# A change to a kernel

A Trainium2 kernel in raw Bass. Each change is traced through the code before it is run; then its result is given, and at the end why.

## The inputs

From the reference program:

~~~python
kernel_name = 'mk_adj_resnorm_d1_adj_r2_44ead8'
_drawn_inputs = setup_inputs
def setup_inputs(seed: int=0):
    np.random.seed(seed)
    _w = jnp.asarray
    def _rec_inputs():
        import jax
        import jax.numpy as jnp
        _gk = jax.random.key(seed)
        x = -1.394e-06 + 0.9999 * jax.random.normal(jax.random.fold_in(_gk, 1), (4096, 256), jnp.float32)
        _a = jax.random.bernoulli(jax.random.fold_in(_gk, 2), 0.000976562, (4096, 4096))
        _a = jnp.logical_or(_a, jnp.swapaxes(_a, -1, -2))
        _a = jnp.logical_or(_a, jnp.eye(4096, dtype=bool))
        adj = _a
        return (x, adj)
    x, adj = _rec_inputs()
    def _L0_gnn_setup():
        import jax, jax.numpy as jnp
        import numpy as np
        import math
        N = 4096
        D_IN = 256
        LOCAL_D = 256
        GLOBAL_D = 256
        key = jax.random.key(seed)
        ks = jax.random.split(key, 16)
        s = 1.0 / math.sqrt(D_IN)
        adj = jax.random.bernoulli(ks[0], 0.01, (N, N))
        adj = adj | jnp.eye(N, dtype=bool)
        return {'adj_matrix': adj, 'x': jax.random.normal(ks[1], (N, D_IN), jnp.float32), 'masked_x': jax.random.normal(ks[2], (N, D_IN), jnp.float32), 'Wlq': jax.random.normal(ks[3], (D_IN, LOCAL_D), jnp.float32) * s, 'Wlk': jax.random.normal(ks[4], (D_IN, LOCAL_D), jnp.float32) * s, 'Wlv': jax.random.normal(ks[5], (D_IN, D_IN), jnp.float32) * s, 'blv': jax.random.normal(ks[6], (D_IN,), jnp.float32) * 0.01, 'Wgq': jax.random.normal(ks[7], (D_IN, GLOBAL_D), jnp.float32) * s, 'Wgk': jax.random.normal(ks[8], (D_IN, GLOBAL_D), jnp.float32) * s, 'Wgv': jax.random.normal(ks[9], (D_IN, D_IN), jnp.float32) * s, 'bgv': jax.random.normal(ks[10], (D_IN,), jnp.float32) * 0.01, 'Wes': jax.random.normal(ks[11], (D_IN, 1), jnp.float32) * s, 'Wev': jax.random.normal(ks[12], (D_IN, D_IN), jnp.float32) * s, 'bev': jax.random.normal(ks[13], (D_IN,), jnp.float32) * 0.01}
    _L0_gnn_all = _L0_gnn_setup()
    _L0_gnn_in = {k: v for k, v in _L0_gnn_all.items() if k in ('masked_x', 'Wlq', 'Wlk', 'Wlv', 'blv', 'Wgq', 'Wgk', 'Wgv', 'bgv', 'Wes', 'Wev', 'bev')}
    del _L0_gnn_all
    return {'x': x, 'adj': adj, 'L0_gnn_masked_x': _L0_gnn_in['masked_x'], 'L0_gnn_Wlq': _L0_gnn_in['Wlq'], 'L0_gnn_Wlk': _L0_gnn_in['Wlk'], 'L0_gnn_Wlv': _L0_gnn_in['Wlv'], 'L0_gnn_blv': _L0_gnn_in['blv'], 'L0_gnn_Wgq': _L0_gnn_in['Wgq'], 'L0_gnn_Wgk': _L0_gnn_in['Wgk'], 'L0_gnn_Wgv': _L0_gnn_in['Wgv'], 'L0_gnn_bgv': _L0_gnn_in['bgv'], 'L0_gnn_Wes': _L0_gnn_in['Wes'], 'L0_gnn_Wev': _L0_gnn_in['Wev'], 'L0_gnn_bev': _L0_gnn_in['bev']}
def setup_inputs(seed=0):
    import zlib
    import numpy as np
    out = dict(_drawn_inputs(seed))
    spreads = {}
    factors = {'L0_gnn_blv': 8.0,
     'L0_gnn_Wgq': 8.0,
     'L0_gnn_Wgk': 8.0,
     'L0_gnn_Wgv': 50.544,
     'L0_gnn_bgv': 64.0,
     'L0_gnn_bev': 64.0}
    for name, (base, spread) in spreads.items():
        noise = np.random.default_rng([zlib.crc32(name.encode()), seed]).standard_normal(out[name].shape)
        drawn = base * np.exp(spread * noise) if base else spread * noise
        out[name] = jnp.asarray(drawn.astype(out[name].dtype))
    for name, factor in factors.items():
        out[name] = (out[name] * factor).astype(out[name].dtype)
    return out
~~~

## The kernel

This version passes the check below. Parts that the changes do not touch are left out, as marked.

~~~python
import concourse.bass as bass
from concourse import mybir
from concourse.alu_op_type import AluOpType as ALU
from contextlib import ExitStack
FP32 = mybir.dt.float32
F32R = mybir.dt.float32r
U8 = mybir.dt.uint8
ACT = mybir.ActivationFunctionType
AX = mybir.AxisListType.X
RMAX = bass.bass_isa.ReduceOp.max
P = 128
N = 4096
D = 256
DC = D // P
KT = N // P
QB = 256
NB = N // QB
QT = QB // P
GK = 4
GW = GK * QB
GB = KT // GK
CG = GB // 2
NG = NB * GB
VW = D + 2
EW = D + 2
OW = D + 3
LAG_SHIFT = 5
LAG_LOW = 6
LAG_PV = 7
LW = 512
NL = N // LW
SCALE = 1.0 / 16.0
MASKED = -1e9
EPS = 1e-5
def started(v):
    return not isinstance(v, int) or v > 0
def held_apart(eng, count, passed):
    if not isinstance(count, int):
        eng.sem_inc(passed, 1)
def build(nc, x, xT, mxT, mx, mask, w, out):
    ctx = ExitStack()
    with ctx:
        def sb(name, shape, dt, to=ctx):
            return to.enter_context(nc.sbuf_tensor(name, shape, dt))
        def pb(name, shape, to=ctx):
            return to.enter_context(nc.psum_tensor(name, shape, FP32))
        def sem(name):
            return ctx.enter_context(nc.semaphore(name))
        q_dram = nc.dram_tensor("queries", (NB, P, DC, QB), FP32, kind="Internal").ap()
        e_dram = nc.dram_tensor("self_values", (NB, P, QT, EW), FP32, kind="Internal").ap()
# ... lines 51 to 56 left out
        consts = sb("consts", [P, 4], FP32)
# ... lines 58 to 66 left out
def prologue(nc, sb, pb, sem, xT, mxT, w, mask, q_dram, e_dram, k_hi, k_lo, v_hi, v_lo, g_val, one, consts,
             q_raw, q_in, mask_in, q_loaded, q_hi_done, q_split, mask_loaded):
    WARM = 5
    XS = 4
    own = ExitStack()
    with own:
# ... lines 73 to 103 left out
        LB = LW // QB
# ... lines 105 to 120 left out
        VP = LW // P // 2
        VT = KT // 2
        LT = LW // P
        HL = NL // 2
        def pieces(eng, body):
            body(0, 0)
            body(1, 1)
            with eng.Fori(1, HL) as u:
                body(2 * u, 0)
                body(2 * u + 1, 1)
        def inner(i):
            return not isinstance(i, int) or i >= 0
        block = own.enter_context(nc.Block())
        @block.sync
        def _(sp):
            rows = "(c p) n -> p c n"
            xs = xT.rearrange("(c p) (l n) -> p l c n", p=P, n=LW)
            ms = mxT.rearrange("(c p) (l n) -> p l c n", p=P, n=LW)
            def wide(name):
                return w[name].rearrange("(a n) -> a n", a=1).broadcast_to([P, D])
            def square(name):
                return w[name].rearrange(rows, p=P)
            weights = {0: [(blv[:], wide("blv"), blv_in)],
                       1: [(wlq[:], square("WlqT"), lqk_in), (wlk[:], square("WlkT"), lqk_in)],
                       3: [(wgk[:], square("Wgk"), global_in), (wgq[:], square("WgqT"), global_in)],
                       4: [(wgv[:], square("Wgv"), global_in), (wev[:, :, 0:D], square("Wev"), self_in)],
                       5: [(bgv[:], wide("bgv"), global_in), (wev[:, 0, D:D + 1], w["Wes"][0:P, :], self_in),
                           (wev[:, 1, D:D + 1], w["Wes"][P:D, :], self_in), (bev[:, 0:D], wide("bev"), self_in)]}
            for i in range(NL):
                if i == XS:
                    sp.wait_ge(first_low, DC)
                if i > XS:
                    sp.wait_ge(key_lo, DC * (i - XS))
                sp.dma_start(stage[:, i % XS], xs[:, i]).then_inc(x_staged[i % XS], 16)
                for to, array, done in weights.get(i, []):
                    sp.dma_start(to, array).then_inc(done, 16)
            def load_m(i, h):
                if inner(i - 2):
                    sp.wait_ge(m_lo_done, i - 1)
                    held_apart(sp, i, sp_aside)
                else:
                    sp.wait_ge(key_lo, DC * (NL - XS + h))
                sp.dma_start(stage[:, h], ms[:, bass.ds(i, 1)].squeeze(1)).then_inc(m_staged[h], 16)
            def store(i):
                for n in range(2):
                    sp.wait_ge(q_taken, DC * i + n + 1)
                    held_apart(sp, i, sp_aside)
                    sp.dma_start(q_dram[bass.ds(LB * i, LB), :, n].rearrange("b p n -> p b n"),
                                 q_out[:, n].rearrange("p (b n) -> p b n", n=QB)).then_inc(q_stored[n], 16)
                    sp.wait_ge(e_done, LT * i + QT * (n + 1))
                    held_apart(sp, i, sp_aside)
                    sp.dma_start(e_dram[bass.ds(LB * i + n, 1)].squeeze(0), e_out[:, QT * n:QT * (n + 1)]).then_inc(e_stored[n], 16)
            load_m(0, 0)
            load_m(1, 1)
            with sp.Fori(1, HL) as u:
                for h in range(2):
                    load_m(2 * u + h, h)
                    store(2 * u - 2 + h)
            for n in range(2):
                sp.wait_ge(q_stored[n], 16 * (NL - 2))
            sp.dma_start(q_raw[:], q_dram[0]).then_inc(q_loaded, 16)
            sp.dma_start(mask_in[:, 0], mask[0, 0]).then_inc(mask_loaded[0], 16)
            sp.dma_start(mask_in[:, 1], mask[0, 1]).then_inc(mask_loaded[1], 16)
            for i in range(NL - 2, NL):
                store(i)
        @block.scalar
        def _(act):
            rows = "(c p) n -> p c n"
            act.dma_start(wlv[:], w["Wlv"].rearrange(rows, p=P)).then_inc(wlv_in, 16)
            def keys_high(i):
                act.wait_ge(x_staged[i % XS], 16 * (i // XS + 1))
                for c in range(DC):
                    nc.scalar.activation(k_hi[:, c, LW * i:LW * (i + 1)], stage[:, i % XS, c], ACT.Copy,
                                         accum_out=x_sum[:, c, i:i + 1]).then_inc(key_hi, 1)
            def values_high(i):
                for n in range(VP):
                    t = VP * i + n
                    act.wait_ge(v_added, t + 1)
                    nc.scalar.activation(v_hi[:, 2 * t:2 * t + 2, 0:D], v_raw[:, n], ACT.Copy).then_inc(v_hi_done, 1)
            keys_high(0)
            act.wait_ge(wlv_in, 16)
            nc.scalar.activation(wlv_hi[:], wlv[:], ACT.Copy).then_inc(wlv_split, 1)
            for i in range(1, NL):
                keys_high(i)
                if i >= 2:
                    values_high(i - 2)
            values_high(NL - 2)
            act.wait_ge(mm_made, 1)
            nc.scalar.activation(mm_hi[:], m_ps[:], ACT.Copy, scale=SCALE).then_inc(mm_hi_done, 1)
            def rows_high(i, h):
                act.wait_ge(m_staged[h], 8 * (i - h) + 16)
                if inner(i - 2):
                    act.wait_ge(e_made, LT * (i - 1))
                nc.scalar.activation(m_hi[h][:], stage[:, h], ACT.Copy).then_inc(m_hi_done, 1)
            def take_queries(i, c, before=True):
                act.wait_ge(q_made, DC * i + c + 1)
                if before:
                    act.wait_ge(q_stored[c], 16 * i)
                nc.scalar.activation(q_out[:, c], q_ps[:, c], ACT.Copy).then_inc(q_taken, 1)
            rows_high(0, 0)
            values_high(NL - 1)
            act.wait_ge(g_score_in, 1)
            act.wait_ge(self_in, 64)
            nc.scalar.activation(wev_hi[:], wev[:], ACT.Copy).then_inc(wev_split, 1)
            act.wait_ge(g_val_made, 1)
            rows_high(1, 1)
            for i in range(2):
                for c in range(DC):
                    take_queries(i, c, i > 0)
                rows_high(i + 2, i)
            with act.Fori(1, HL - 1) as u:
                for h in range(2):
                    for c in range(DC):
                        take_queries(2 * u + h, c)
                    rows_high(2 * u + 2 + h, h)
            for c in range(DC):
                take_queries(NL - 2, c)
            act.wait_ge(q_loaded, 16)
            nc.scalar.activation(q_in[:, 0, 0], q_raw[:], ACT.Copy).then_inc(q_hi_done, 1)
            for c in range(DC):
                take_queries(NL - 1, c)
        @block.gpsimd
        def _(pool):
            nc.gpsimd.memset(one[:], 1.0).then_inc(tidy, 1)
            nc.gpsimd.memset(consts[:, 0:2], -0.5).then_inc(tidy, 1)
            nc.gpsimd.memset(consts[:, 2:4], 1.0).then_inc(tidy, 1)
            nc.gpsimd.memset(bev[:, D:EW], 0.0).then_inc(tidy, 1)
            for i in range(1, NL):
                for c in range(DC):
                    pool.wait_ge(key_hi, DC * i + c + 1)
                    at = slice(LW * i, LW * (i + 1))
                    nc.gpsimd.tensor_tensor(k_lo[:, c, at], stage[:, i % XS, c], k_hi[:, c, at], ALU.subtract).then_inc(key_lo, 1)
        @block.vector
        def _(dve):
            nc.vector.memset(zeros[:], 0.0).then_inc(zeros_made, 1)
            dve.wait_ge(tidy, 4)
            nc.vector.tensor_copy(v_hi[:, :, D:VW], one[:, 0:2].unsqueeze(1).broadcast_to([P, KT, 2])).then_inc(tidy, 1)
            for c in range(DC):
                dve.wait_ge(key_hi, c + 1)
# ... lines 260 to 263 left out
            def add_bias(t, n):
                dve.wait_ge(v_made, t + 1)
                if inner(t - VP):
                    dve.wait_ge(v_hi_done, t - VP + 1)
                    dve.wait_ge(v_lo_done, t - VP + 1)
                nc.vector.tensor_tensor(v_raw[:, n], v_ps[:, n], blv[:].unsqueeze(1).broadcast_to([P, 2, D]),
                                        ALU.add).then_inc(v_added, 1)
            def values_low(t, n):
                dve.wait_ge(v_added, t + 1)
                dve.wait_ge(v_hi_done, t + 1)
                at = slice(2 * t, 2 * t + 2)
                nc.vector.tensor_tensor(v_lo[:, at], v_raw[:, n], v_hi[:, at, 0:D], ALU.subtract).then_inc(v_lo_done, 1)
            def body(i):
                for n in range(VP):
                    t = VP * i + n
                    add_bias(t, n)
                    if inner(t - 1):
                        values_low(t - 1, (n - 1) % VP)
            def rows_low(i, h):
                dve.wait_ge(m_hi_done, i + 1)
                if inner(i - 2):
                    dve.wait_ge(e_made, LT * (i - 1))
                nc.vector.tensor_tensor(m_lo[h][:], stage[:, h], m_hi[h][:], ALU.subtract).then_inc(m_lo_done, 1)
# ... lines 287 to 289 left out
            dve.wait_ge(key_hi, DC * NL)
            nc.vector.tensor_reduce(x_bar[:], x_sum[:], AX, ALU.add).then_inc(mean_made, 1)
            dve.wait_ge(mean_made, 1)
            nc.vector.tensor_scalar(x_bar[:], x_bar[:], 1.0 / N, None, ALU.mult).then_inc(mean_made, 1)
            dve.wait_ge(mean_made, 2)
            nc.vector.tensor_copy(x_wide[:], x_bar[:].unsqueeze(2).broadcast_to([P, DC, P])).then_inc(mean_made, 1)
            body(NL - 2)
            dve.wait_ge(mm_hi_done, 1)
# ... lines 298 to 314 left out
            dve.wait_ge(global_in, 64)
            nc.vector.tensor_tensor(g_val[:], g_ps[:, 16:16 + D], bgv[:], ALU.add).then_inc(g_val_done, 1)
            rows_low(1, 1)
            def self_bias(i, before=True):
                for t in range(LT):
                    dve.wait_ge(e_made, LT * i + t + 1)
                    if before and t % QT == 0:
                        dve.wait_ge(e_stored[t // QT], 16 * i)
                    nc.vector.tensor_tensor(e_out[:, t], e_ps[:, t % 2, 0:EW], bev[:], ALU.add).then_inc(e_done, 1)
            self_bias(0, False)
            rows_low(2, 0)
# ... lines 326 to 336 left out
        def _(pe):
            def product(out, hi, lo, rhs_hi, rhs_lo):
                steps = [(c, a, b) for c in range(DC) for a, b in ((hi, rhs_hi), (hi, rhs_lo), (lo, rhs_hi))]
                for n, (c, a, b) in enumerate(steps):
                    last = nc.tensor.matmul(out, a(c), b(c), start=(n == 0), stop=(n == len(steps) - 1))
                return last
            def values(i, n):
                t = VP * i + n
                if n == 0:
                    pe.wait_ge(*((key_lo, DC * i) if i else (first_low, DC)))
                if inner(t - 2):
                    pe.wait_ge(v_added, t - 1)
                for k in range(2):
                    at = slice((2 * t + k) * P, (2 * t + k + 1) * P)
                    last = product(v_ps[:, n, k], lambda c: k_hi[:, c, at], lambda c: k_lo[:, c, at],
                                   lambda c: wlv_hi[:, c], lambda c: wlv_lo[:, c])
                last.then_inc(v_made, 1)
            def body(i, h):
                for n in range(VP):
                    values(i, n)
# ... lines 357 to 390 left out
            def queries(i, h, j):
                if j == 0:
                    pe.wait_ge(m_hi_done, i + 1)
                    pe.wait_ge(m_lo_done, i + 1)
                if inner(i - 1):
                    pe.wait_ge(q_taken, DC * (i - 1) + j + 1)
                at = slice(P * j, P * (j + 1))
                product(q_ps[:, j], lambda c: mm_hi[:, c, at], lambda c: mm_lo[:, c, at],
                        lambda c: m_hi[h][:, c], lambda c: m_lo[h][:, c]).then_inc(q_made, 1)
            def self_values(i, h, t):
                at = slice(P * t, P * (t + 1))
                if inner(i - 1) or t >= 2:
                    pe.wait_ge(e_done, LT * i + t - 1)
                product(e_ps[:, t % 2, 0:EW], lambda c: m_hi[h][:, c, at], lambda c: m_lo[h][:, c, at],
                        lambda c: wev_hi[:, c], lambda c: wev_lo[:, c]).then_inc(e_made, 1)
            def body(i, h):
                for j in range(DC):
                    queries(i, h, j)
                    if not inner(i - 1) and j == 0:
                        pe.wait_ge(wev_split, 2)
                    for t in range(2 * j, 2 * j + 2):
                        self_values(i, h, t)
            pieces(pe, body)
    return [(done, 16 * NL) for done in q_stored + e_stored]
def attention(nc, sb, pb, sem, x, mx, mask, out, q_dram, e_dram, k_hi, k_lo, v_hi, v_lo, g_val, one, consts,
              q_raw, q_in, mask_in, q_loaded, q_hi_done, q_split, mask_loaded, last_stores):
    ring = sb("ring", [P, GB, GW], FP32)
# ... lines 418 to 421 left out
    o_in = sb("o_in", [P, 2, QT, OW + 1], FP32)
    e_in = sb("e_in", [P, QT, EW], FP32)
    mx_in = sb("mx_in", [P, QT, D], FP32)
    y_rows = sb("y_rows", [P, QT, D], FP32)
    tops = sb("tops", [P, QT, 4], FP32)
    neg_max = sb("neg_max", [P, QT], FP32)
    part_w = sb("part_w", [P, QT, 4], FP32)
    part_sum = sb("part_sum", [P, QT, 4], FP32)
    prod = sb("prod", [P, QT, 4], FP32)
    denom = sb("denom", [P, QT], FP32)
    rden = sb("rden", [P, QT], FP32)
    share = sb("share", [P, QT, 4], FP32)
    stats = sb("stats", [P, QT, 6], FP32)
    mean_var = sb("mean_var", [P, QT, 2], FP32)
    var_eps = sb("var_eps", [P, QT], FP32)
    rstd = sb("rstd", [P, QT], FP32)
    shift = sb("shift", [P, QT], FP32)
    s_ps = pb("s_ps", [P, 2, GW])
    o_ps = pb("o_ps", [P, 2, QT, 512])
    mx_loaded, e_loaded, x_loaded, y_stored = sem("mx_loaded"), sem("e_loaded"), sem("x_loaded"), sem("y_stored")
    scores_ready, pv_done = sem("scores_ready"), sem("pv_done")
    slot_filled, chunk_max = sem("slot_filled"), sem("chunk_max")
    masked, top_steps, shifted, lo_ready = sem("masked"), sem("top_steps"), sem("shifted"), sem("lo_ready")
    exp_done, hi_ready = sem("exp_done"), sem("hi_ready")
    o_taken, part_w_ready, scaled, normed = sem("o_taken"), sem("part_w_ready"), sem("scaled"), sem("normed")
    negmax_steps, share_steps, merged, stat_steps, shift_ready = (
        sem("negmax_steps"), sem("share_steps"), sem("merged"), sem("stat_steps"), sem("shift_ready"))
    sums_ready, join_steps = sem("sums_ready"), sem("join_steps")
    summed, y_ready, rstd_steps = sem("summed"), sem("y_ready"), sem("rstd_steps")
    sp_passed, dve_passed, pool_passed = sem("sp_passed"), sem("dve_passed"), sem("pool_passed")
    TOPS = 5
    NEG, SHARE, STAT, SUMS, JOIN = 4, 4, 4, 3, 4 * QT
    def bodies(eng, body, first, last, end=NB):
        for b in range(first):
            body(b)
        with eng.Fori(first, end) as b:
            body(b)
        for b in range(end, last + 1):
            body(b)
    def group(b, j):
        g = b * GB + j
        return g if not isinstance(b, int) or 0 <= g < NG else None
    def ending(b, behind):
        return b - behind if not isinstance(b, int) or 0 <= b - behind < NB else None
    def closes(b):
        return isinstance(b, int) and b == NB - 1
    def drains(b):
        return isinstance(b, int) and b >= NB
    def short_end(e):
        return isinstance(e, int) and e == NB - 1
    def parts_joined(eng, e):
        if short_end(e):
            eng.wait_ge(join_steps, JOIN)
        elif started(e + 1):
            eng.wait_ge(summed, SUMS * (e + 1))
    rows = "(b t p) d -> b p t d"
    x_rows, mx_rows, out_rows = (a.rearrange(rows, t=QT, p=P) for a in (x, mx, out))
    block = nc.Block()
    with block:
        @block.sync
        def _(sp):
            for done, count in last_stores:
                sp.wait_ge(done, count)
            def body(b):
                here, one_back, two_back, three_back = (ending(b, n) for n in range(4))
                def mask_piece(m):
                    if started(GB * b + 2 * m - 2):
                        sp.wait_ge(masked, GB * b + 2 * m - 2)
                        held_apart(sp, b, sp_passed)
                    sp.dma_start(mask_in[:, m % 2], mask[b, m]).then_inc(mask_loaded[m % 2], 16)
                if here is not None and started(b):
                    mask_piece(0)
                if three_back is not None:
                    sp.wait_ge(normed, QT * (three_back + 1))
                    sp.dma_start(out_rows[three_back], y_rows[:]).then_inc(y_stored, 16)
                if here is not None:
                    if not (isinstance(b, int) and b + 1 >= NB):
                        sp.wait_ge(q_split, b + 1)
                        held_apart(sp, b, sp_passed)
                        sp.dma_start(q_raw[:], q_dram[bass.ds(b + 1, 1)].squeeze(0)).then_inc(q_loaded, 16)
                    if started(b):
                        mask_piece(1)
                if two_back is not None:
                    if started(two_back):
                        sp.wait_ge(merged, two_back)
                    sp.dma_start(mx_in[:], mx_rows[two_back]).then_inc(mx_loaded, 16)
                if here is not None:
                    mask_piece(2)
                if two_back is not None:
                    if short_end(two_back):
                        sp.wait_ge(y_stored, 16 * two_back)
                    else:
                        sp.wait_ge(summed, SUMS * (two_back + 1))
                    sp.dma_start(y_rows[:], x_rows[two_back]).then_inc(x_loaded, 16)
                if one_back is not None:
                    if started(one_back):
                        parts_joined(sp, one_back - 1)
                        held_apart(sp, b, sp_passed)
                        sp.wait_ge(e_loaded, 16 * one_back)
                    sp.dma_start(e_in[:], e_dram[one_back]).then_inc(e_loaded, 16)
                if here is not None:
                    mask_piece(3)
            bodies(sp, body, 3, NB + 2, NB - 1)
            sp.wait_ge(y_stored, 16 * NB)
        @block.tensor
        def _(pe):
            def scores(b, j):
                g = group(b, j)
                if g is None:
                    return
                if j == 0:
                    pe.wait_ge(q_split, b + 1)
                if started(g - 1):
                    pe.wait_ge(masked, g - 1)
                par = b % 2
                for k in range(GK):
                    tile = GK * j + k
                    at = slice(P * tile, P * (tile + 1))
                    steps = [(c, a, h) for c in range(DC) for a, h in ((k_hi, 0), (k_hi, 1), (k_lo, 0))]
                    for n, (c, a, h) in enumerate(steps):
                        q = q_in[:, par, h, c] if isinstance(b, int) else q_in[:, bass.ds(par, 1), h, c].squeeze(1)
                        last = nc.tensor.matmul(s_ps[:, j % 2, QB * k:QB * (k + 1)], a[:, c, at], q,
                                                start=(n == 0), stop=(n == len(steps) - 1))
                last.then_inc(scores_ready, 1)
            def weigh(b, j):
                p = group(b, j)
                if p is None:
                    return
                chunk = 2 * b + j // CG
                par = (j // CG) % 2
                pe.wait_ge(lo_ready, p + 1)
                if j % CG == 0:
                    if started(chunk - 1):
                        pe.wait_ge(o_taken, chunk - 1)
                    for t in range(QT):
                        nc.tensor.matmul(o_ps[:, par, t, D + 2:D + 3], c_max[0:1, par, P * t:P * (t + 1)],
                                         one[0:1, 0:1], start=True, stop=True)
                for k in range(GK):
                    tile = GK * (j % GB) + k
                    for t in range(QT):
                        o = o_ps[:, par, t]
                        at = slice(QB * k + P * t, QB * k + P * (t + 1))
                        first = j % CG == 0 and k == 0
                        final = j % CG == CG - 1 and k == GK - 1
                        nc.tensor.matmul(o[:, 0:VW], p_hi[:, j % 2, at], v_hi[:, tile], start=first, stop=False)
                        nc.tensor.matmul(o[:, 0:D], p_hi[:, j % 2, at], v_lo[:, tile], start=False, stop=False)
                        last = nc.tensor.matmul(o[:, 0:VW], p_lo[:, j % 2, at], v_hi[:, tile], start=False, stop=final)
                last.then_inc(pv_done, 1)
            def body(b):
                for j in range(GB):
                    scores(b, j)
                    weigh(b, j - LAG_PV)
            bodies(pe, body, 2, NB)
        @block.vector
        def _(dve):
            def shift_scores(b, j):
                p = group(b, j)
                if p is None:
                    return
                if j % CG == 0:
                    dve.wait_ge(chunk_max, 2 * b + j // CG + 1)
                s = ring[:, j % GB].rearrange("p (k q) -> p k q", q=QB)
                m = c_max[:, (j // CG) % 2].unsqueeze(1).broadcast_to([P, GK, QB])
                nc.vector.tensor_tensor(s, s, m, ALU.subtract).then_inc(shifted, 1)
            def mask_scores(b, j):
                g = group(b, j)
                if g is None:
                    return
                m = j // 2
                dve.wait_ge(scores_ready, g + 1)
                dve.wait_ge(slot_filled, g + 1)
                dve.wait_ge(mask_loaded[m % 2], 16 * (2 * b + m // 2 + 1))
                held_apart(dve, b, dve_passed)
                nc.vector.copy_predicated(ring[:, j], mask_in[:, m % 2, GW * (j % 2):GW * (j % 2 + 1)],
                                          s_ps[:, j % 2]).then_inc(masked, 1)
            def running_max(b, j):
                g, at, done = group(b, j), j % CG, TOPS * (2 * b + j // CG)
                if g is None or at == 0:
                    return
                dve.wait_ge(masked, g + 1)
                if at == 1:
                    if started(done):
                        dve.wait_ge(top_steps, done)
                        dve.wait_ge(chunk_max, 2 * b + j // CG)
                    nc.vector.tensor_tensor(top[:], ring[:, j - 1], ring[:, j], ALU.max).then_inc(top_steps, 1)
                else:
                    dve.wait_ge(top_steps, done + at - 1)
                    nc.vector.tensor_tensor(top[:], top[:], ring[:, j], ALU.max).then_inc(top_steps, 1)
            def fold_max(b, j):
                g, at, done = group(b, j), j % CG, TOPS * (2 * b + j // CG)
                if g is not None and at == CG - 1:
                    dve.wait_ge(top_steps, done + 3)
                    nc.vector.tensor_tensor(top[:, 0:2 * QB], top[:, 0:2 * QB], top[:, 2 * QB:4 * QB],
                                            ALU.max).then_inc(top_steps, 1)
                    dve.wait_ge(top_steps, done + 4)
                    nc.vector.tensor_tensor(top[:, 0:QB], top[:, 0:QB], top[:, QB:2 * QB], ALU.max).then_inc(top_steps, 1)
            def low_parts(b, j):
                p = group(b, j)
                if p is None:
                    return
                dve.wait_ge(hi_ready, p + 1)
                if started(p - 1):
                    dve.wait_ge(pv_done, p - 1)
                nc.vector.tensor_tensor(p_lo[:, j % 2], ring[:, j % GB], p_hi[:, j % 2], ALU.subtract).then_inc(lo_ready, 1)
            def row_max(e):
                dve.wait_ge(o_taken, 2 * (e + 1))
                dve.wait_ge(e_loaded, 16 * (e + 1))
                if started(e):
                    dve.wait_ge(part_w_ready, QT * e)
                for c in range(2):
                    nc.vector.tensor_copy(tops[:, :, c:c + 1], o_in[:, c, :, D + 2:D + 3]).then_inc(negmax_steps, 1)
                nc.vector.tensor_copy(tops[:, :, 2:4], e_in[:, :, D:D + 2]).then_inc(negmax_steps, 1)
                dve.wait_ge(negmax_steps, NEG * e + 3)
                nc.vector.tensor_reduce(neg_max[:], tops[:], AX, ALU.max, negate=True).then_inc(negmax_steps, 1)
            def shares(e):
                dve.wait_ge(part_w_ready, QT * (e + 1))
                dve.wait_ge(sums_ready, 2 * (e + 1))
                nc.vector.tensor_tensor(prod[:], part_w[:], part_sum[:], ALU.mult).then_inc(share_steps, 1)
                dve.wait_ge(share_steps, SHARE * e + 1)
                nc.vector.tensor_reduce(denom[:], prod[:], AX, ALU.add).then_inc(share_steps, 1)
                dve.wait_ge(share_steps, SHARE * e + 2)
                nc.vector.reciprocal(rden[:], denom[:]).then_inc(share_steps, 1)
                dve.wait_ge(share_steps, SHARE * e + 3)
                if started(e):
                    dve.wait_ge(scaled, 4 * QT * e)
                nc.vector.tensor_tensor(share[:], part_w[:], rden[:].unsqueeze(2).broadcast_to([P, QT, 4]),
                                        ALU.mult).then_inc(share_steps, 1)
            def join_parts(e):
                for n, part in enumerate((None, o_in[:, 0], e_in, g_val)):
                    for t in range(QT):
                        total = o_in[:, 1, t, 0:D]
                        if n == 0:
                            dve.wait_ge(share_steps, SHARE * (e + 1))
                            last = nc.vector.tensor_scalar(total, total, share[:, t, 1:2], None, ALU.mult)
                        else:
                            dve.wait_ge(join_steps, QT * (n - 1) + t + 1)
                            one_part = part[:] if n == 3 else part[:, t, 0:D]
                            last = nc.vector.scalar_tensor_tensor(total, one_part, share[:, t, (None, 0, 2, 3)[n]:(None, 1, 3, 4)[n]],
                                                                  total, ALU.mult, ALU.add)
                        last.then_inc(join_steps, 1)
            def merge(e):
                parts_joined(dve, e)
                dve.wait_ge(mx_loaded, 16 * (e + 1))
                nc.vector.tensor_tensor(o_in[:, 1, :, 0:D], o_in[:, 1, :, 0:D], mx_in[:], ALU.max).then_inc(merged, 1)
                if short_end(e):
                    dve.wait_ge(merged, e + 1)
                    dve.wait_ge(x_loaded, 16 * (e + 1))
                    nc.vector.tensor_tensor(o_in[:, 1, :, 0:D], o_in[:, 1, :, 0:D], y_rows[:], ALU.add).then_inc(y_ready, 1)
            def moments(e):
                dve.wait_ge(y_ready, e + 1)
                for t in range(QT):
                    nc.vector.bn_stats(stats[:, t], o_in[:, 1, t, 0:D]).then_inc(stat_steps, 1)
                dve.wait_ge(stat_steps, STAT * e + QT)
                if started(e):
                    dve.wait_ge(rstd_steps, 2 * e)
                    dve.wait_ge(shift_ready, e)
                    held_apart(dve, e, dve_passed)
                for t in range(QT):
                    nc.vector.bn_aggr(mean_var[:, t], stats[:, t]).then_inc(stat_steps, 1)
            def norm_shift(e):
                dve.wait_ge(stat_steps, STAT * (e + 1))
                dve.wait_ge(rstd_steps, 2 * (e + 1))
                if started(e):
                    dve.wait_ge(normed, QT * e)
                nc.vector.scalar_tensor_tensor(shift[:], mean_var[:, :, 0], -1.0, rstd[:], ALU.mult, ALU.mult).then_inc(shift_ready, 1)
            def body(b):
                one_back, two_back = ending(b, 1), ending(b, 2)
                closing, draining = closes(b), drains(b)
                for j in range(GB):
                    if j == 7 and closing:
                        row_max(one_back)
                    mask_scores(b, j)
                    if j == 0 and draining:
                        low_parts(b, j - LAG_LOW)
                    shift_scores(b, j - LAG_SHIFT)
                    if not (j == 0 and draining):
                        low_parts(b, j - LAG_LOW)
                    running_max(b, j)
                    fold_max(b, j)
                    if two_back is not None:
                        early = 1 if draining and not short_end(two_back) else 0
                        if j == 0 - early:
                            shares(two_back)
                        if j == 3 - early:
                            if short_end(two_back):
                                join_parts(two_back)
                            merge(two_back)
                        if j == 4 - early:
                            moments(two_back)
                        if j == 5 - early:
                            norm_shift(two_back)
                    if j == 7 and one_back is not None:
                        if closing:
                            shares(one_back)
                        else:
                            row_max(one_back)
            bodies(dve, body, 3, NB + 1, NB - 1)
        @block.scalar
        def _(act):
            def queries_high(b):
                act.wait_ge(q_loaded, 16 * (b + 1))
                if started(GB * (b - 1)):
                    act.wait_ge(scores_ready, GB * (b - 1))
                nc.scalar.activation(q_in[:, bass.ds(b % 2, 1), 0].squeeze(1), q_raw[:], ACT.Copy).then_inc(q_hi_done, 1)
            def exponentials(b, j):
                p = group(b, j)
                if p is None:
                    return
                act.wait_ge(shifted, p + 1)
                nc.scalar.activation(ring[:, j % GB], ring[:, j % GB], ACT.Exp).then_inc(exp_done, 1)
                act.wait_ge(exp_done, p + 1)
                if started(p - 1):
                    act.wait_ge(pv_done, p - 1)
                nc.scalar.activation(p_hi[:, j % 2], ring[:, j % GB], ACT.Copy).then_inc(hi_ready, 1)
            def take_output(e, c):
                act.wait_ge(pv_done, CG * (2 * e + c + 1))
                if not started(e) and c == 0:
                    for done, count in last_stores:
                        act.wait_ge(done, count)
                if started(e) and c == 0:
                    parts_joined(act, e - 1)
                if started(e) and c == 1:
                    act.wait_ge(normed, QT * e)
                nc.scalar.activation(o_in[:, c, :, 0:OW], o_ps[:, c, :, 0:OW], ACT.Copy).then_inc(o_taken, 1)
            def part_weights(e):
                act.wait_ge(negmax_steps, NEG * e + 4)
                if started(e):
                    act.wait_ge(share_steps, SHARE * e)
                for t in range(QT):
                    nc.scalar.activation(part_w[:, t], tops[:, t], ACT.Exp, bias=neg_max[:, t:t + 1]).then_inc(part_w_ready, 1)
            def scale_parts(e):
                act.wait_ge(share_steps, SHARE * (e + 1))
                if started(e):
                    act.wait_ge(y_stored, 16 * e)
                for t in range(QT):
                    own = (o_in[:, 0, t, 0:D], o_in[:, 1, t, 0:D], e_in[:, t, 0:D])
                    for n, (part, to) in enumerate([(a, a) for a in own] + [(g_val[:], y_rows[:, t])]):
                        nc.scalar.activation(to, part, ACT.Copy, scale=share[:, t, n:n + 1]).then_inc(scaled, 1)
            def normalise(e):
                act.wait_ge(shift_ready, e + 1)
                for t in range(QT):
                    nc.scalar.activation(y_rows[:, t], o_in[:, 1, t, 0:D], ACT.Identity, bias=shift[:, t:t + 1],
                                         scale=rstd[:, t:t + 1]).then_inc(normed, 1)
            def body(b):
                one_back, two_back = ending(b, 1), ending(b, 2)
                for j in range(GB):
                    if two_back is not None:
                        early = 1 if drains(b) and not short_end(two_back) else 0
                        if j == 0 - early:
                            part_weights(two_back)
                        if j == 1 and not drains(b):
                            scale_parts(two_back)
                        if j == 6 - early:
                            normalise(two_back)
                    if one_back is not None:
                        if j == 5:
                            take_output(one_back, 0)
                        if j == 7:
                            take_output(one_back, 1)
                    if j == 2 and ending(b, -1) is not None:
                        queries_high(b + 1)
                    exponentials(b, j - LAG_SHIFT)
                    if j == 7 and closes(b):
                        part_weights(one_back)
            bodies(act, body, 3, NB + 1, NB - 1)
        @block.gpsimd
        def _(pool):
            def fill(slot):
                nc.gpsimd.memset(ring[:, slot], MASKED).then_inc(slot_filled, 1)
            def queries_low(b):
                pool.wait_ge(q_hi_done, b + 1)
                if started(GB * (b - 1)):
                    pool.wait_ge(scores_ready, GB * (b - 1))
                q = q_in[:, bass.ds(b % 2, 1)].squeeze(1)
                nc.gpsimd.tensor_tensor(q[:, 1], q_raw[:], q[:, 0], ALU.subtract).then_inc(q_split, 1)
            def refill(b, j):
                p = group(b, j)
                if p is None or (isinstance(b, int) and p + GB >= NG):
                    return
                pool.wait_ge(lo_ready, p + 1)
                held_apart(pool, p, pool_passed)
                fill(j % GB)
            def all_max(b, j):
                g = group(b, j)
                if g is None:
                    return
                chunk, par = 2 * b + j // CG, j // CG
                pool.wait_ge(top_steps, TOPS * (chunk + 1))
                if started(chunk - 1):
                    pool.wait_ge(shifted, CG * (chunk - 1))
                    pool.wait_ge(pv_done, CG * (chunk - 2) + 1)
                    held_apart(pool, chunk, pool_passed)
                nc.gpsimd.partition_all_reduce(c_max[:, par], top[:, 0:QB], P, RMAX).then_inc(chunk_max, 1)
            def part_sums(e):
                pool.wait_ge(o_taken, 2 * (e + 1))
                if started(e):
                    pool.wait_ge(share_steps, SHARE * e)
                for c in range(2):
                    nc.gpsimd.tensor_tensor(part_sum[:, :, c:c + 1], o_in[:, c, :, D:D + 1], consts[:, 2:4].unsqueeze(2),
                                            ALU.mult).then_inc(sums_ready, 1)
            def scale_parts(e):
                pool.wait_ge(share_steps, SHARE * (e + 1))
                pool.wait_ge(y_stored, 16 * e)
                for t in range(QT):
                    own = (o_in[:, 0, t, 0:D], o_in[:, 1, t, 0:D], e_in[:, t, 0:D])
                    for n, (part, to) in enumerate([(a, a) for a in own] + [(g_val[:], y_rows[:, t])]):
                        nc.gpsimd.tensor_scalar(to, part, share[:, t, n:n + 1], None, ALU.mult).then_inc(scaled, 1)
            def sum_parts(e):
                pool.wait_ge(scaled, 4 * QT * (e + 1))
                nc.gpsimd.tensor_tensor(o_in[:, 1, :, 0:D], o_in[:, 1, :, 0:D], o_in[:, 0, :, 0:D], ALU.add).then_inc(summed, 1)
                pool.wait_ge(summed, SUMS * e + 1)
                nc.gpsimd.tensor_tensor(o_in[:, 1, :, 0:D], o_in[:, 1, :, 0:D], e_in[:, :, 0:D], ALU.add).then_inc(summed, 1)
                pool.wait_ge(summed, SUMS * e + 2)
                nc.gpsimd.tensor_tensor(o_in[:, 1, :, 0:D], o_in[:, 1, :, 0:D], y_rows[:], ALU.add).then_inc(summed, 1)
            def add_x(e):
                pool.wait_ge(merged, e + 1)
                pool.wait_ge(x_loaded, 16 * (e + 1))
                nc.gpsimd.tensor_tensor(o_in[:, 1, :, 0:D], o_in[:, 1, :, 0:D], y_rows[:], ALU.add).then_inc(y_ready, 1)
            def inverse_std(e):
                pool.wait_ge(stat_steps, STAT * (e + 1))
                if started(e):
                    pool.wait_ge(normed, QT * e)
                    held_apart(pool, e, pool_passed)
                nc.gpsimd.tensor_scalar(var_eps[:], mean_var[:, :, 1], EPS, 1.0, ALU.add, ALU.mult).then_inc(rstd_steps, 1)
                pool.wait_ge(rstd_steps, 2 * e + 1)
                nc.gpsimd.tensor_tensor(rstd[:], var_eps[:], consts[:, 0:2], ALU.pow).then_inc(rstd_steps, 1)
            for slot in range(GB):
                fill(slot)
            nc.gpsimd.memset(part_sum[:], 1.0).then_inc(pool_passed, 1)
            pool.wait_ge(pool_passed, 1)
            def body(b):
                one_back, two_back = ending(b, 1), ending(b, 2)
                for j in range(GB):
                    if two_back is not None:
                        if j == 0 and drains(b) and not short_end(two_back):
                            scale_parts(two_back)
                        if j == 2 and not short_end(two_back):
                            sum_parts(two_back)
                        if j == 4 and not short_end(two_back):
                            add_x(two_back)
                        if j == 5:
                            inverse_std(two_back)
                    refill(b, j - LAG_LOW)
                    if j == 7 and one_back is not None:
                        part_sums(one_back)
                    if j % CG == CG - 1:
                        all_max(b, j)
                    if j == 3 and ending(b, -1) is not None:
                        queries_low(b + 1)
            bodies(pool, body, 3, NB + 1, NB - 1)
def kernel(**inputs):
    import numpy as np
# ... lines 874 to 877 left out
    def given(name, a):
        a = np.ascontiguousarray(a)
        arrays["in_" + name] = a
        return nc.dram_tensor("in_" + name, a.shape, mybir.dt.from_np(a.dtype), kind="ExternalInput").ap()
    x = np.asarray(inputs["x"])
    mx = np.asarray(inputs["L0_gnn_masked_x"])
    adj = np.asarray(inputs["adj"])
    mask = adj.T.reshape(GB // 2, 2 * GK, P, NB, QB).transpose(3, 0, 2, 1, 4).reshape(NB, GB // 2, P, 2 * GW)
    w = {}
    for name in ("Wlv", "blv", "Wgk", "Wgv", "bgv", "Wes", "Wev", "bev"):
# ... lines 888 to 891 left out
    out = nc.dram_tensor("result", (N, D), FP32, kind="ExternalOutput").ap()
# ... lines 893 to 896 left out
~~~

## The check

Each version is built for the chip and then run in the instruction-level simulator with its race detector on. The run must end, and the outputs must be finite and agree with the reference within bounds. A version can fail by a data race, a semaphore race, a deadlock, NaN or inf, wrong values, a read of memory that it has not written, or a refusal by the build. The simulator fills memory that was never written with NaN and refuses most reads of bytes that still belong to an earlier tile.

## Change 1, to the kernel above

~~~diff
--- before.py
+++ after.py
@@ -469,6 +469,14 @@
         return isinstance(b, int) and b >= NB
     def short_end(e):
         return isinstance(e, int) and e == NB - 1
+    def freed(slot, width):
+        return ring[:, slot, 0:QT * width].rearrange("p (t n) -> p t n", t=QT)
+    def sums_of(e, c):
+        return freed(0, OW + 1) if c == 1 and short_end(e) else o_in[:, c]
+    def x_of(e):
+        return freed(1 + e - (NB - 2), D) if x_in_ring(e) else y_rows[:]
+    def x_in_ring(e):
+        return isinstance(e, int) and e >= NB - 2
     def parts_joined(eng, e):
         if short_end(e):
             eng.wait_ge(join_steps, JOIN)
@@ -508,11 +516,11 @@
                 if here is not None:
                     mask_piece(2)
                 if two_back is not None:
-                    if short_end(two_back):
-                        sp.wait_ge(y_stored, 16 * two_back)
+                    if x_in_ring(two_back):
+                        sp.wait_ge(lo_ready, NG - GB + 2 + two_back - (NB - 2))
                     else:
                         sp.wait_ge(summed, SUMS * (two_back + 1))
-                    sp.dma_start(y_rows[:], x_rows[two_back]).then_inc(x_loaded, 16)
+                    sp.dma_start(x_of(two_back), x_rows[two_back]).then_inc(x_loaded, 16)
                 if one_back is not None:
                     if started(one_back):
                         parts_joined(sp, one_back - 1)
@@ -629,7 +637,7 @@
                 if started(e):
                     dve.wait_ge(part_w_ready, QT * e)
                 for c in range(2):
-                    nc.vector.tensor_copy(tops[:, :, c:c + 1], o_in[:, c, :, D + 2:D + 3]).then_inc(negmax_steps, 1)
+                    nc.vector.tensor_copy(tops[:, :, c:c + 1], sums_of(e, c)[:, :, D + 2:D + 3]).then_inc(negmax_steps, 1)
                 nc.vector.tensor_copy(tops[:, :, 2:4], e_in[:, :, D:D + 2]).then_inc(negmax_steps, 1)
                 dve.wait_ge(negmax_steps, NEG * e + 3)
                 nc.vector.tensor_reduce(neg_max[:], tops[:], AX, ALU.max, negate=True).then_inc(negmax_steps, 1)
@@ -647,9 +655,10 @@
                 nc.vector.tensor_tensor(share[:], part_w[:], rden[:].unsqueeze(2).broadcast_to([P, QT, 4]),
                                         ALU.mult).then_inc(share_steps, 1)
             def join_parts(e):
+                sums = sums_of(e, 1)
                 for n, part in enumerate((None, o_in[:, 0], e_in, g_val)):
                     for t in range(QT):
-                        total = o_in[:, 1, t, 0:D]
+                        total = sums[:, t, 0:D]
                         if n == 0:
                             dve.wait_ge(share_steps, SHARE * (e + 1))
                             last = nc.vector.tensor_scalar(total, total, share[:, t, 1:2], None, ALU.mult)
@@ -662,15 +671,16 @@
             def merge(e):
                 parts_joined(dve, e)
                 dve.wait_ge(mx_loaded, 16 * (e + 1))
-                nc.vector.tensor_tensor(o_in[:, 1, :, 0:D], o_in[:, 1, :, 0:D], mx_in[:], ALU.max).then_inc(merged, 1)
+                rows = sums_of(e, 1)[:, :, 0:D]
+                nc.vector.tensor_tensor(rows, rows, mx_in[:], ALU.max).then_inc(merged, 1)
                 if short_end(e):
                     dve.wait_ge(merged, e + 1)
                     dve.wait_ge(x_loaded, 16 * (e + 1))
-                    nc.vector.tensor_tensor(o_in[:, 1, :, 0:D], o_in[:, 1, :, 0:D], y_rows[:], ALU.add).then_inc(y_ready, 1)
+                    nc.vector.tensor_tensor(rows, rows, x_of(e), ALU.add).then_inc(y_ready, 1)
             def moments(e):
                 dve.wait_ge(y_ready, e + 1)
                 for t in range(QT):
-                    nc.vector.bn_stats(stats[:, t], o_in[:, 1, t, 0:D]).then_inc(stat_steps, 1)
+                    nc.vector.bn_stats(stats[:, t], sums_of(e, 1)[:, t, 0:D]).then_inc(stat_steps, 1)
                 dve.wait_ge(stat_steps, STAT * e + QT)
                 if started(e):
                     dve.wait_ge(rstd_steps, 2 * e)
@@ -698,23 +708,22 @@
                         low_parts(b, j - LAG_LOW)
                     running_max(b, j)
                     fold_max(b, j)
+                    if j == 7 and draining and one_back is not None:
+                        row_max(one_back)
                     if two_back is not None:
-                        early = 1 if draining and not short_end(two_back) else 0
-                        if j == 0 - early:
+                        late = 2 if draining and not short_end(two_back) else 0
+                        if j == 0:
                             shares(two_back)
-                        if j == 3 - early:
+                        if j == 3 + late:
                             if short_end(two_back):
                                 join_parts(two_back)
                             merge(two_back)
-                        if j == 4 - early:
+                        if j == 4 + late:
                             moments(two_back)
-                        if j == 5 - early:
+                        if j == 5 + late:
                             norm_shift(two_back)
-                    if j == 7 and one_back is not None:
-                        if closing:
-                            shares(one_back)
-                        else:
-                            row_max(one_back)
+                    if j == 7 and one_back is not None and not closing and not draining:
+                        row_max(one_back)
             bodies(dve, body, 3, NB + 1, NB - 1)
         @block.scalar
         def _(act):
@@ -740,9 +749,9 @@
                         act.wait_ge(done, count)
                 if started(e) and c == 0:
                     parts_joined(act, e - 1)
-                if started(e) and c == 1:
+                if started(e) and c == 1 and not short_end(e):
                     act.wait_ge(normed, QT * e)
-                nc.scalar.activation(o_in[:, c, :, 0:OW], o_ps[:, c, :, 0:OW], ACT.Copy).then_inc(o_taken, 1)
+                nc.scalar.activation(sums_of(e, c)[:, :, 0:OW], o_ps[:, c, :, 0:OW], ACT.Copy).then_inc(o_taken, 1)
             def part_weights(e):
                 act.wait_ge(negmax_steps, NEG * e + 4)
                 if started(e):
@@ -759,19 +768,20 @@
                         nc.scalar.activation(to, part, ACT.Copy, scale=share[:, t, n:n + 1]).then_inc(scaled, 1)
             def normalise(e):
                 act.wait_ge(shift_ready, e + 1)
+                if short_end(e):
+                    act.wait_ge(y_stored, 16 * e)
                 for t in range(QT):
-                    nc.scalar.activation(y_rows[:, t], o_in[:, 1, t, 0:D], ACT.Identity, bias=shift[:, t:t + 1],
+                    nc.scalar.activation(y_rows[:, t], sums_of(e, 1)[:, t, 0:D], ACT.Identity, bias=shift[:, t:t + 1],
                                          scale=rstd[:, t:t + 1]).then_inc(normed, 1)
             def body(b):
                 one_back, two_back = ending(b, 1), ending(b, 2)
                 for j in range(GB):
                     if two_back is not None:
-                        early = 1 if drains(b) and not short_end(two_back) else 0
-                        if j == 0 - early:
+                        if j == 0 and not (drains(b) and not short_end(two_back)):
                             part_weights(two_back)
                         if j == 1 and not drains(b):
                             scale_parts(two_back)
-                        if j == 6 - early:
+                        if j == (7 if drains(b) else 6):
                             normalise(two_back)
                     if one_back is not None:
                         if j == 5:
@@ -817,7 +827,7 @@
                 if started(e):
                     pool.wait_ge(share_steps, SHARE * e)
                 for c in range(2):
-                    nc.gpsimd.tensor_tensor(part_sum[:, :, c:c + 1], o_in[:, c, :, D:D + 1], consts[:, 2:4].unsqueeze(2),
+                    nc.gpsimd.tensor_tensor(part_sum[:, :, c:c + 1], sums_of(e, c)[:, :, D:D + 1], consts[:, 2:4].unsqueeze(2),
                                             ALU.mult).then_inc(sums_ready, 1)
             def scale_parts(e):
                 pool.wait_ge(share_steps, SHARE * (e + 1))
@@ -836,7 +846,7 @@
             def add_x(e):
                 pool.wait_ge(merged, e + 1)
                 pool.wait_ge(x_loaded, 16 * (e + 1))
-                nc.gpsimd.tensor_tensor(o_in[:, 1, :, 0:D], o_in[:, 1, :, 0:D], y_rows[:], ALU.add).then_inc(y_ready, 1)
+                nc.gpsimd.tensor_tensor(o_in[:, 1, :, 0:D], o_in[:, 1, :, 0:D], x_of(e), ALU.add).then_inc(y_ready, 1)
             def inverse_std(e):
                 pool.wait_ge(stat_steps, STAT * (e + 1))
                 if started(e):
~~~

### Trace

1. Hunks in order.
- Helpers `freed`, `sums_of`, `x_of`, `x_in_ring`: views of `ring` slot 0 (columns 0:520) for the sums of e=15, and of slots 1 and 2 (columns 0:512) for the x rows of e=14 and e=15.
- SP: the x load for e=14 and e=15 goes to `ring`, gated by `lo_ready` instead of `summed` or `y_stored`.
- DVE `row_max`, `join_parts`, `merge`, `moments`: operands go through `sums_of` and `x_of`.
- DVE `body`: `early` is dropped and `late` = 2 added; `shares(14)` moves from b=15, j=7 to b=16, j=0; `row_max(15)` moves ahead of the `two_back` block.
- ACT: `take_output(15, 1)` writes ring slot 0 and loses its `normed` wait; `normalise` gains a `y_stored` wait for e=15 and moves to j=7 while draining; the `part_weights` condition is reworded.
- Pool: `part_sums` and `add_x` use the new views.

2. Constants. NB=16, GB=8, CG=4, NG=128, QT=2, LAG_LOW=6. For DVE, ACT and Pool, b=0..2 are unrolled, 3..14 are in the Fori, and 15, 16, 17 are unrolled. In the Fori `b` is not an int, so `short_end`, `x_in_ring`, `closes` and `drains` are all False. The views there are `o_in[:, c]` and `y_rows[:]` as before, with `late` = 0. On a middle trip such as b=8, DVE runs shares(6) at j=0, merge at 3, moments at 4, norm_shift at 5 and row_max(7) at 7. ACT runs normalise(6) at 6. These are the places used before.

3. Are the helper views legal? 2*260 = 520 and 2*256 = 512 both fit within GW=1024. The rearrange splits one contiguous run per partition, in SBUF, FP32. `x_of` names `x_in_ring` before its definition, but it is called only later, so the closure resolves. Nothing is refused here.

4. Is ring slot 1 free when x for e=14 lands? SP at b=16 waits `sp.wait_ge(lo_ready, NG - GB + 2 + two_back - (NB - 2))` = 122. That value is reached by low_parts of p=121, and 121 % 8 = 1. Low_parts is the last reader of the slot, after `hi_ready`, and `refill` returns for p ≥ 120. For e=15 the count is 123, p=122, slot 2. The DVE accesses precede the increment and the ACT ones precede it through `hi_ready`, so the DMA is ordered behind all of them.

5. Is ring slot 0 free for `take_output(15, 1)`? It waits `pv_done` ≥ 4*(30+1+1) = 128. PE issues that last weigh after `lo_ready` 128, and p=120 in slot 0 was subtracted at `lo_ready` 121. The dropped `normed` wait guarded `o_in[:, 1]`, which this copy no longer writes. Columns 0:259 are written before `row_max` reads column 258 and `part_sums` reads column 256, both behind `o_taken` 32.

6. b=15 (one_back=14, two_back=13, late=0). DVE at j=7 runs row_max(14) before mask_scores. ACT at j=7 first does take_output(14, 1), waiting `normed` ≥ 28 from normalise(13) at j=6, and then part_weights(14) through `closes(b)`. Pool runs part_sums(14) at j=7. Row_max(14) needs `o_taken` 30, and ACT's take_output(14, 1) comes before its exponentials of that slot and waits on work already issued: `pv_done` 120 is p=119, whose low_parts ran at b=15, j=5. Nothing is circular here. The `e_loaded` 240 wait is met by SP's load of e=14, which needs `summed` 42 from sum_parts(13) at j=2.

7. b=16 (one_back=15, two_back=14), list per engine.
- DVE: late=2, since `draining and not short_end(two_back)`. Shares(14) at j=0, merge(14) at j=5, moments(14) at j=6. At j=7, in text order, come row_max(15) and then norm_shift(14).
- ACT: `if j == 0 and not (drains(b) and not short_end(two_back))` skips part_weights(14), already done. Take_output(15, 0) is at j=5. At j=7 the `two_back` block comes first with `normalise(14)`, since `7 if drains(b)`, and the `one_back` block then does take_output(15, 1).
- Pool: scale_parts(14) j=0, sum_parts j=2, add_x j=4, inverse_std j=5, part_sums(15) j=7.

8. Are the two j=7 orders compatible? DVE's row_max(15) begins with `dve.wait_ge(o_taken, 2 * (e + 1))` = 32. `o_taken` receives one increment per take_output, two per e over 16 values of e, so 32 in all. The thirty-second is take_output(15, 1) and no other instruction can supply it. ACT issues that after normalise(14), whose first line is `act.wait_ge(shift_ready, e + 1)` = 15. `shift_ready` rises by one per norm_shift. Norm_shift(0) to norm_shift(13) give 14 by the end of b=15, and the fifteenth is norm_shift(14).

9. Could norm_shift(14) be issued earlier on DVE? Its only site is `if j == 5 + late`, which is j=7 at b=16, inside `if two_back is not None:`. That text stands below `if j == 7 and draining and one_back is not None: row_max(one_back)`. `ending(16, 1)` is 15, not None, so row_max(15) is emitted first. Each engine's own stream of waits is sequential, so DVE sits at `o_taken` ≥ 32 with the counter at 31 while ACT sits at `shift_ready` ≥ 15 with the counter at 14. Pool's part_sums(15) also needs `o_taken` 32, so it cannot help. The cycle has no outside supplier.

10. Does the pre-change order show the difference? There norm_shift(14) came at j=4 and row_max(15) at j=7, with normalise(14) at ACT j=5, so ACT was past `shift_ready` before take_output(15, 1). The move of both to j=7 with opposite orders closed the loop.

11. Can anything fail before this point? Pool's scale_parts(14) waits `share_steps` 60, given by shares(14) at DVE j=0. SP's b=16 load of e_in for e=15 waits `summed` 45, from Pool j=2. Merge(14) needs `mx_loaded` 240, gated by `merged` 14. Add_x(14) reads slot 1 behind `x_loaded` 240. All are satisfied, and no unordered access appears on the way. The e=15 uses of slots 0 and 2 are never reached. Parts of the prologue are left out, but the change does not touch them.

12. Weighing. The forecast is a hang on every schedule in drain trip b=16: DVE in row_max(15) waits for ACT's last take_output, while ACT in normalise(14) waits for DVE's norm_shift(14). No race, wrong value or build refusal was found that would be met earlier.

Verdict before the run: it deadlocks (chance of passing: 2 in 100).

### Result

The version deadlocked.

~~~text
DeadlockException: Deadlock detected!
simulate(): machine quiescent with 8 timeline(s) still parked — deadlock:
  Core 0: ACT waits for DVE, DVE waits for ACT.
  The program has branches, so an instruction said to be still to come may never run.
  Core 0: ACT is stuck at I-3685 (Activation, kernel.py:774): shift_ready (Sem170) is 14 and must be >= 15. DVE I-3281 (TensorScalarPtr, kernel.py:696) would add 1, but comes 6 instructions after I-3272, where DVE is stuck; 1 more instruction would add to it.
  Core 0: DVE is stuck at I-3272 (EventSemaphore, just before kernel.py:640): o_taken (Sem162) is 31 and must be >= 32. ACT I-3688 (Activation, kernel.py:754) would add 1, but comes 2 instructions after I-3685, where ACT is stuck.
  Core 0: PL is stuck at I-3997 (EventSemaphore, just before kernel.py:830): o_taken (Sem162) is 31 and must be >= 32. ACT I-3688 (Activation, kernel.py:754) would add 1, but comes 2 instructions after I-3685, where ACT is stuck.
  Core 0: SP is stuck at I-1279 (DMACopy, kernel.py:504): normed (Sem165) is 28 and must be >= 30. ACT I-3685 (Activation, kernel.py:774) would add 1, but ACT is stuck at it; 3 more instructions would add to it.
  Core 0: PE is stuck at I-4013 (EventSemaphore, just after kernel.py:576): barrier_Pool_Activation_PE_DVE_SP_release (Sem97) is 0 and must be >= 1. PL I-4020 (EventSemaphore) would add 4, but comes 9 instructions after I-3997, where PL is stuck.
~~~

## Trying a fix

Steps 7 to 9 found it. ACT waits in `normalise(14)` for `shift_ready` 15 at 14; DVE waits in `row_max(15)` for `o_taken` 32 at 31. A repair must put `take_output(15, 1)` first on ACT, matching DVE's new order; its `normed` wait is already gone.

~~~diff
--- before.py
+++ after.py
@@ -782,5 +782,5 @@
                         if j == 1 and not drains(b):
                             scale_parts(two_back)
-                        if j == (7 if drains(b) else 6):
+                        if j == 6 and not drains(b):
                             normalise(two_back)
                     if one_back is not None:
@@ -789,4 +789,6 @@
                         if j == 7:
                             take_output(one_back, 1)
+                    if j == 7 and two_back is not None and drains(b):
+                        normalise(two_back)
                     if j == 2 and ending(b, -1) is not None:
                         queries_high(b + 1)
~~~

The last copy needs only `pv_done` 128, so `o_taken` reaches 32, `row_max(15)` runs and `norm_shift(14)` releases `normalise(14)`. The copy fills `ring` slot 0, while `normalise(14)` reads `o_in[:, 1]`, so they do not overlap. `e_loaded` 256 needs `summed` 45 and no later `normed`. The risk is the b=17 tail, hidden so far: slots 0 and 2, `y_stored` 240 and `x_loaded` 256. Recounted, all are supplied and ordered, so a pass is likely. Chance of passing: 90 in 100.

The patched version passed the check.

The pass confirms that both waits are now met and that the b=17 tail forecast as the risk ends cleanly; the patched version was not run on a chip. It cures the fault, and `normalise(14)` now follows the last copy's `pv_done` wait. "A repair must put `take_output(15, 1)` first on ACT" is too strong: issuing `norm_shift(14)` before `row_max(15)` on DVE would also break this cycle, but it was not run.

## Why change 1 failed

The rule comes from the code: an engine meets its waits in stream order, so an increment placed behind a blocked wait supplies nobody. Before the change `normalise(14)` stood ahead of `take_output(15, 1)` on ACT, and `norm_shift(14)` stood ahead of `row_max(15)` on DVE. A chip would hang too (not run). The Trainium skill's page "Debugging Trainium Hangs" lists an unsatisfiable set of semaphore waits as a cause of hangs.

The trace in hindsight. Steps 7 to 9 decided it and hold; the message bears them out.
Step 10 holds: the earlier placement was norm_shift(14) at 5-1 = 4 and normalise(14) at 6-1 = 5, ahead of `take_output(15, 1)` at 7.
The pass of the patched version supports steps 4 and 5 in the simulator: `lo_ready` 122 and 123 for slots 1 and 2, and `pv_done` 128 for slot 0. The failing run never reached the e=15 uses of slots 0 and 2.
Step 11 left the prologue aside; nothing in the finding rested on it.

To carry over. When a change moves waits or increments within an engine's stream, list each engine's waits and increments in the order in which it issues them, and check that they close no cycle, through two engines or more, in which each engine waits for an increment that the next one issues only after its own blocked wait.
